# A change to a kernel

A Trainium2 kernel in raw Bass for eight cores. Each change is traced through the code before it is run; then its result is given, and at the end why.

## The inputs

From the reference program:

~~~python
kernel_name = 'mk_recurrent_d1_jaxref_2048_3093e5'
def setup_inputs(seed: int = 0):
    np.random.seed(seed)
    _w = jnp.asarray
    def _L0_attn_setup():
        import jax, jax.numpy as jnp
        import numpy as np
        D_MODEL = 2048
        N_STATE = 256
        RANK = 64
        LEVELS = int(np.log2(N_STATE))
        B, S = (4, 4096)
        def _apply_butterfly(state, A_factors):
            b, s, n = state.shape
            x = state.reshape((b, s) + (2,) * LEVELS)
            for lvl in range(LEVELS):
                ax = 2 + lvl
                x = jnp.moveaxis(jnp.tensordot(x, A_factors[lvl], axes=[[ax], [0]]), -1, ax)
            return x.reshape(b, s, n)
        key = jax.random.key(seed)
        ks = jax.random.split(key, 7)
        u = jax.random.normal(ks[0], (B, S, D_MODEL), dtype=jnp.float32)
        A_factors = jax.random.normal(ks[1], (LEVELS, 2, 2), dtype=jnp.float32)
        A_factors = A_factors / jnp.linalg.norm(A_factors, axis=-1, keepdims=True)
        W_b_rank = jax.random.normal(ks[2], (D_MODEL, RANK), dtype=jnp.float32) * (1.0 / np.sqrt(D_MODEL))
        W_b_state = jax.random.normal(ks[3], (RANK, N_STATE), dtype=jnp.float32) * (1.0 / np.sqrt(RANK))
        W_c_rank = jax.random.normal(ks[4], (N_STATE, RANK), dtype=jnp.float32) * (1.0 / np.sqrt(N_STATE))
        W_c_model = jax.random.normal(ks[5], (RANK, D_MODEL), dtype=jnp.float32) * (1.0 / np.sqrt(RANK))
        D_vec = jax.random.normal(ks[6], (D_MODEL,), dtype=jnp.float32) * 0.02
        return {'u': u, 'A_factors': A_factors, 'W_b_rank': W_b_rank, 'W_b_state': W_b_state, 'W_c_rank': W_c_rank, 'W_c_model': W_c_model, 'D_vec': D_vec}
    _L0_attn_in = _L0_attn_setup()
    def _L0_ffn_setup():
        import jax, jax.numpy as jnp
        import numpy as np
        QMAX = 127.0
        QMIN = -128.0
        key = jax.random.key(seed)
        k1, k2, k3 = jax.random.split(key, 3)
        B, N, D, O = (4, 4096, 2048, 2048)
        x = jax.random.normal(k1, (B, N, D), dtype=jnp.float32)
        weight = jax.random.normal(k2, (O, D), dtype=jnp.float32)
        bias = jax.random.normal(k3, (O,), dtype=jnp.float32)
        return {'x': x, 'weight': weight, 'bias': bias}
    _L0_ffn_in = _L0_ffn_setup()
    _d = {
        "L0_attn_u": _L0_attn_in["u"],
        "L0_attn_A_factors": _L0_attn_in["A_factors"],
        "L0_attn_W_b_rank": _L0_attn_in["W_b_rank"],
        "L0_attn_W_b_state": _L0_attn_in["W_b_state"],
        "L0_attn_W_c_rank": _L0_attn_in["W_c_rank"],
        "L0_attn_W_c_model": _L0_attn_in["W_c_model"],
        "L0_attn_D_vec": _L0_attn_in["D_vec"],
        "L0_ffn_weight": _L0_ffn_in["weight"],
        "L0_ffn_bias": _L0_ffn_in["bias"],
    }
    _x0 = _d["L0_attn_u"]
    _d["L0_attn_u"] = jax.random.normal(jax.random.fold_in(jax.random.key(seed), 1), (8, 4096, 2048), dtype=_x0.dtype)
    del _x0
    return _d
~~~

## The kernel

This version passes the check below.

~~~python
import numpy as np
import concourse.bass as bass
import concourse.mybir as mybir
from concourse.bass_utils import run_bass_kernel_spmd
from contextlib import ExitStack
F32 = mybir.dt.float32
F16 = mybir.dt.float16
ALU = mybir.AluOpType
AX = mybir.AxisListType
ACT = mybir.ActivationFunctionType
C = 32
NT = 16
D = 2048
EPS = 1e-5
M32 = float(1.5 * 2.0 ** 23)
M16 = 1536.0
NU = 6
NX = 4
SR = 8
NS = 4
NM, VS, QM, PW, RP, XS, A2 = 0, 1, 2, 3, 5, 7, 8
def ring(i, n):
    return 16 * (i // n + 1)
def build():
    nc = bass.Bass("TRN2", target_bir_lowering=False,
                   detect_race_conditions=False)
    u_h = nc.dram_tensor("u", [C * 128, D], F32, kind="ExternalInput").ap()
    A_h = nc.dram_tensor("A", [8, 2, 2], F32, kind="ExternalInput").ap()
    wbr_h = nc.dram_tensor("Wbr", [D, 64], F32, kind="ExternalInput").ap()
    wbs_h = nc.dram_tensor("Wbs", [64, 256], F32, kind="ExternalInput").ap()
    wcr_h = nc.dram_tensor("Wcr", [256, 64], F32, kind="ExternalInput").ap()
    wcm_h = nc.dram_tensor("Wcm", [64, D], F32, kind="ExternalInput").ap()
    dv_h = nc.dram_tensor("Dv", [D], F32, kind="ExternalInput").ap()
    wff_h = nc.dram_tensor("Wff", [D, D], F32, kind="ExternalInput").ap()
    bias_h = nc.dram_tensor("bias", [D], F32, kind="ExternalInput").ap()
    out_h = nc.dram_tensor("out", [C * 128, D], F32, kind="ExternalOutput").ap()
    with ExitStack() as es:
        sb = lambda n, s, dt=F32: es.enter_context(nc.sbuf_tensor(n, s, dt))
        pes = ExitStack()
        stg = [pes.enter_context(nc.sbuf_tensor(f"stg{i}", [128, D], F32)) for i in range(NS)]
        wq = pes.enter_context(nc.sbuf_tensor("wq", [128, 2, D], F16))
        pes.close()
        y16 = sb("y16", [128, 2, D], F16)
        zs = sb("zs", [128, 2, D], F16)
        xn = sb("xn", [128, 2, D], F16)
        uB5 = sb("ub5", [128, D])
        uB4 = sb("ub4", [128, D])
        ub = [sb(f"ub{i}", [128, D]) for i in range(4)] + [uB4, uB5]
        wT = sb("wT", [128, NT, D], F16)
        drep = sb("drep", [128, D], F16)
        brep = sb("brep", [128, D], F16)
        q32 = sb("q32", [128, D])
        v16 = sb("v16", [128, 2, D], F16)
        xT = sb("xT", [128, NX, NT, 128], F16)
        wbr16 = sb("wbr16", [128, NT, 64], F16)
        wcm16 = sb("wcm16", [128, D], F16)
        z2sb = sb("z2sb", [128, 2, 128], F16)
        stats = sb("stats", [128, SR, 16])
        wstat = sb("wstat", [128, NT, 4])
        exn = sb("exn", [128, 2])
        cst = sb("cst", [128, 1])
        ones32 = sb("ones32", [128, 128])
        ones16 = sb("ones16", [1, 128], F16)
        ident = sb("ident", [128, 128])
        ident16 = sb("ident16", [128, 128], F16)
        abuf = sb("abuf", [1, 32])
        arep = sb("arep", [64, 32])
        wbsA = sb("wbsA", [64, 256])
        wbsB = sb("wbsB", [64, 256])
        wbsT = sb("wbsT", [128, 2, 64])
        wcrS = sb("wcrS", [128, 2, 64])
        wsmT = sb("wsmT", [64, 128])
        wbrS = sb("wbrS", [128, NT, 64])
        ffnps = es.enter_context(nc.psum_tensor("ffnps", [128, D], F32))
        pps = ExitStack()
        tps = pps.enter_context(nc.psum_tensor("tps", [128, 2, NT, 128], F16))
        pps.close()
        zps = es.enter_context(nc.psum_tensor("zps", [128, D], F32))
        sem = lambda n: es.enter_context(nc.semaphore(n))
        ab_ld = sem("ab_ld")
        sm_ld = sem("sm_ld")
        wbr_ld = sem("wbr_ld")
        wcm_ld = sem("wcm_ld")
        row_ld = sem("row_ld")
        w_ld = [sem(f"w_ld{i}") for i in range(NS)]
        u_ld = [sem(f"u_ld{i}") for i in range(NU)]
        x_tr = [sem(f"x_tr{i}") for i in range(NX)]
        o_st = [sem(f"o_st{i}") for i in range(NU)]
        o_last = sem("o_last")
        d_cst = sem("d_cst")
        d_bf = sem("d_bf")
        d_ws = sem("d_ws")
        d_wd = sem("d_wd")
        d_we = sem("d_we")
        d_qm = sem("d_qm")
        d_sm = sem("d_sm")
        d_v = sem("d_v")
        d_rnd = sem("d_rnd")
        d_t = sem("d_t")
        d_s = sem("d_s")
        d_y = sem("d_y")
        d_sg = sem("d_sg")
        d_out = sem("d_out")
        a_pre = sem("a_pre")
        a_wbr = sem("a_wbr")
        a_wq = sem("a_wq")
        a_we = sem("a_we")
        a_sum = sem("a_sum")
        a_sq = sem("a_sq")
        a_xn = sem("a_xn")
        a_z2 = sem("a_z2")
        a_zs = sem("a_zs")
        a_silu = sem("a_silu")
        p_pre = sem("p_pre")
        p_wt = sem("p_wt")
        p_z2 = sem("p_z2")
        p_z3 = sem("p_z3")
        p_ffn = sem("p_ffn")
        g_iota = sem("g_iota")
        g_pow = sem("g_pow")
        block = es.enter_context(nc.Block())
        st = lambda c, k, n=1: stats[:, c % SR, k:k + n]
        L = C - 1
        PARTS = [(0, 1024), (1024, 1536), (1536, 2048)]
        ycount = lambda c, h: 2 * c + h + 1 if c >= 2 else 2 * h + c + 1
        ybank = lambda c, h: h if c >= 2 else c
        zcount = lambda c, h: 4 * (c // 2) + 2 * h + c % 2 + 1
        @block.sync
        def _(sync):
            def uload(c):
                if c >= NU:
                    sync.wait_ge(o_st[c % NU], ring(c - NU, NU))
                sync.dma_start(out=ub[c % NU][:],
                               in_=u_h[c * 128:(c + 1) * 128, :]).then_inc(u_ld[c % NU], 16)
            def transpose(c):
                sync.wait_ge(d_v, c + 1)
                if c >= NX:
                    sync.wait_ge(p_ffn, ycount(c - NX, 1))
                sync.dma_start_transpose(out=xT[:, c % NX, :, :],
                                         in_=v16[:, c % 2, :]).then_inc(x_tr[c % NX], 16)
            sync.wait_ge(w_ld[0], 16)
            uload(0)
            uload(1)
            sync.dma_start(out=ub[3][0:64, :], in_=wcm_h).then_inc(wcm_ld, 16)
            uload(2)
            transpose(0)
            transpose(1)
            sync.wait_ge(a_pre, 6)
            uload(3)
            sync.wait_ge(a_wq, NT)
            sync.wait_ge(p_wt, NT)
            uload(4)
            uload(5)
            transpose(2)
            transpose(3)
            transpose(4)
            transpose(5)
            uload(6)
            uload(7)
            for a in range(4, C - 2, 2):
                if a + 4 < C:
                    uload(a + 4)
                transpose(a + 2)
                transpose(a + 3)
                if a + 5 < C:
                    uload(a + 5)
            for k, (lo, hi) in enumerate(PARTS):
                sync.wait_ge(d_out, L + k + 1)
                sync.dma_start(out=out_h[L * 128:C * 128, lo:hi],
                               in_=ub[L % NU][:, lo:hi]).then_inc(o_last, 16)
            for i in range(NU - 1):
                sync.wait_ge(o_st[(L - NU + 1 + i) % NU], ring(L - NU + 1 + i, NU))
            sync.wait_ge(o_last, 48)
        @block.scalar
        def _(scalar):
            scalar.preload_act_table(ACT.Silu)
            scalar.dma_start(out=abuf[:], in_=A_h.rearrange("a b c -> (a b c)").rearrange(
                "(a b) -> a b", a=1)).then_inc(ab_ld, 16)
            scalar.dma_start(out=wbsA[:], in_=wbs_h).then_inc(sm_ld, 16)
            scalar.dma_start(out=wcrS[:], in_=wcr_h.rearrange("(j p) n -> p j n", p=128)
                             ).then_inc(sm_ld, 16)
            scalar.dma_start(out=wbrS[:], in_=wbr_h.rearrange("(t p) n -> p t n", p=128)
                             ).then_inc(wbr_ld, 16)
            def evict(done, dst, src):
                scalar.wait_ge(p_pre, done)
                scalar.activation(out=dst, in_=src, func=ACT.Identity).then_inc(a_pre, 1)
            def quant(oc):
                scalar.wait_ge(d_ws, 3 * oc + 3)
                if oc >= 2:
                    scalar.wait_ge(p_wt, oc - 1)
                scalar.activation(out=wq[:, oc % 2, :], in_=stg[oc % NS][:], func=ACT.Identity,
                                  scale=wstat[:, oc, 2:3], bias=cst[:, 0:1]).then_inc(a_wq, 1)
            def wevict(oc):
                scalar.wait_ge(p_wt, oc + 1)
                scalar.activation(out=wT[:, 8:16, oc * 128:(oc + 1) * 128],
                                  in_=tps[:, oc % 2, 8:16, :],
                                  func=ACT.Identity).then_inc(a_we, 1)
            def msum(c):
                scalar.wait_ge(u_ld[c % NU], ring(c, NU))
                if c >= 1:
                    scalar.wait_ge(d_qm, c)
                if c >= SR:
                    scalar.wait_ge(d_y, 2 * (c - SR) + 2)
                scalar.activation(out=q32[:], in_=ub[c % NU][:], func=ACT.Identity,
                                  scale=-1.0 / D, accum_out=st(c, NM)).then_inc(a_sum, 1)
            def msquare(c):
                scalar.wait_ge(a_sum, c + 1)
                scalar.activation(out=q32[:], in_=ub[c % NU][:], func=ACT.Square,
                                  bias=st(c, NM), accum_out=st(c, VS)).then_inc(a_sq, 1)
            def moments(c):
                msum(c)
                msquare(c)
            def xnorm(c):
                scalar.wait_ge(d_v, c + 1)
                if c >= 2:
                    scalar.wait_ge(d_s, c - 1)
                scalar.activation(out=xn[:, c % 2, :], in_=v16[:, c % 2, :], func=ACT.Identity,
                                  scale=st(c, XS)).then_inc(a_xn, 1)
            def z2evict(p):
                scalar.wait_ge(p_z2, 2 * p + 2)
                if p >= 2:
                    scalar.wait_ge(p_z3, 4 * (p - 2) + 4)
                scalar.activation(out=z2sb[:, p % 2, :], in_=zps[:, 0:128] if p else ffnps[:, 1024:1152],
                                  func=ACT.Identity).then_inc(a_z2, 1)
            def zevict(c, h):
                if c >= 2:
                    scalar.wait_ge(d_out, c - 1)
                scalar.wait_ge(p_z3, zcount(c, h))
                scalar.activation(out=zs[:, c % 2, h * 1024:(h + 1) * 1024],
                                  in_=zps[:, (c % 2) * 1024:(c % 2 + 1) * 1024], func=ACT.Identity,
                                  scale=st(c, XS)).then_inc(a_zs, 1)
            def silu(c):
                scalar.wait_ge(d_y, ycount(c, 1))
                scalar.activation(out=y16[:, c % 2, :], in_=y16[:, c % 2, :],
                                  func=ACT.Silu).then_inc(a_silu, 1)
            evict(1, arep[:], ffnps[0:64, 0:32])
            evict(2, drep[:], zps[:])
            evict(3, brep[:], ffnps[:])
            evict(4, wbsT[:], ffnps[:, 0:128].rearrange("p (a b) -> p a b", a=2))
            evict(5, wsmT[:], ffnps[0:64, 512:640])
            scalar.wait_ge(d_cst, 7)
            SUM = {2: 0, 4: 1, 8: 2, 11: 3}
            for oc in range(NT):
                if oc in SUM:
                    msum(SUM[oc])
                if oc - 1 in SUM:
                    msquare(SUM[oc - 1])
                quant(oc)
                if oc >= 1:
                    wevict(oc - 1)
                if oc == 5:
                    evict(6, wcm16[:], ffnps[:])
                if oc == 7:
                    scalar.wait_ge(wbr_ld, 16)
                    scalar.activation(out=wbr16[:], in_=wbrS[:], func=ACT.Identity).then_inc(a_wbr, 1)
                if oc == 10:
                    z2evict(0)
            wevict(NT - 1)
            xnorm(0)
            xnorm(1)
            zevict(0, 0)
            zevict(1, 0)
            moments(4)
            zevict(0, 1)
            zevict(1, 1)
            silu(0)
            z2evict(1)
            xnorm(2)
            moments(5)
            xnorm(3)
            for a in range(2, C, 2):
                zevict(a, 0)
                silu(a - 1)
                if a > 2 and a + 3 < C:
                    moments(a + 3)
                zevict(a + 1, 0)
                if a + 4 < C:
                    moments(a + 4)
                zevict(a, 1)
                silu(a)
                zevict(a + 1, 1)
                if a + 2 < C:
                    xnorm(a + 2)
                    z2evict(a // 2 + 1)
                    xnorm(a + 3)
            for k, (lo, hi) in enumerate(PARTS):
                scalar.wait_ge(d_y, 2 * L + k + 1)
                scalar.activation(out=y16[:, L % 2, lo:hi], in_=y16[:, L % 2, lo:hi],
                                  func=ACT.Silu).then_inc(a_silu, 1)
        @block.vector
        def _(vector):
            vector.memset(exn[:], -0.5).then_inc(d_cst, 1)
            vector.memset(ones32[:], 1.0).then_inc(d_cst, 1)
            vector.memset(ones16[:], 1.0).then_inc(d_cst, 1)
            vector.memset(cst[:, 0:1], M16).then_inc(d_cst, 1)
            vector.wait_ge(g_iota, 1)
            vector.tensor_single_scalar(out=ident[:], in_=ident[:], scalar=0.0,
                                        op=ALU.is_equal).then_inc(d_cst, 1)
            vector.wait_ge(d_cst, 5)
            vector.tensor_copy(out=ident16[:], in_=ident[:]).then_inc(d_cst, 1)
            vector.engine_nop().then_inc(d_cst, 1)
            vector.wait_ge(a_pre, 1)
            vector.wait_ge(sm_ld, 32)
            cur, nxt = wbsA, wbsB
            for lvl in range(8):
                s = 2 ** (7 - lvl)
                vsrc = cur.ap().rearrange("p (nb two s) -> p nb two s", two=2, s=s)
                vdst = nxt.ap().rearrange("p (nb two s) -> p nb two s", two=2, s=s)
                for j in range(2):
                    vector.tensor_scalar(out=vdst[:, :, j, :], in0=vsrc[:, :, 1, :],
                                         scalar1=arep[:, 4 * lvl + 2 + j:4 * lvl + 3 + j],
                                         scalar2=None, op0=ALU.mult).then_inc(d_bf, 1)
                for j in range(2):
                    vector.wait_ge(d_bf, 4 * lvl + 1 + j)
                    vector.scalar_tensor_tensor(out=vdst[:, :, j, :], in0=vsrc[:, :, 0, :],
                                                scalar=arep[:, 4 * lvl + j:4 * lvl + j + 1],
                                                in1=vdst[:, :, j, :], op0=ALU.mult,
                                                op1=ALU.add).then_inc(d_bf, 1)
                vector.wait_ge(d_bf, 4 * lvl + 4)
                cur, nxt = nxt, cur
            def wscale(oc):
                vector.wait_ge(w_ld[oc % NS], ring(oc, NS))
                vector.reduce_max(out=wstat[:, oc, 0:1], in_=stg[oc % NS][:], axis=AX.X,
                                  apply_absolute_value=True).then_inc(d_ws, 1)
                vector.wait_ge(d_ws, 3 * oc + 1)
                vector.tensor_scalar(out=wstat[:, oc, 1:2], in0=wstat[:, oc, 0:1], scalar1=1e-8,
                                     scalar2=1.0 / 127.0, op0=ALU.max,
                                     op1=ALU.mult).then_inc(d_ws, 1)
                vector.wait_ge(d_ws, 3 * oc + 2)
                vector.reciprocal(out=wstat[:, oc, 2:3], in_=wstat[:, oc, 1:2]).then_inc(d_ws, 1)
            def wback(oc):
                vector.wait_ge(a_wq, oc + 1)
                vector.tensor_scalar(out=wq[:, oc % 2, :], in0=wq[:, oc % 2, :], scalar1=M16,
                                     scalar2=wstat[:, oc, 1:2], op0=ALU.subtract,
                                     op1=ALU.mult).then_inc(d_wd, 1)
            def wevict(oc):
                vector.wait_ge(p_wt, oc + 1)
                vector.tensor_copy(out=wT[:, 0:8, oc * 128:(oc + 1) * 128],
                                   in_=tps[:, oc % 2, 0:8, :]).then_inc(d_we, 1)
            def rowmax(c):
                vector.wait_ge(a_sq, c + 1)
                vector.reduce_max(out=st(c, QM), in_=q32[:], axis=AX.X).then_inc(d_qm, 1)
                vector.tensor_scalar(out=st(c, PW), in0=st(c, VS), scalar1=127.0 * 127.0 / D,
                                     scalar2=127.0 * 127.0 * EPS, op0=ALU.mult,
                                     op1=ALU.add).then_inc(d_sm, 1)
                vector.wait_ge(d_qm, c + 1)
                vector.wait_ge(d_sm, 4 * c + 1)
                vector.scalar_tensor_tensor(out=st(c, PW + 1), in0=st(c, PW), scalar=1e-24,
                                            in1=st(c, QM), op0=ALU.mult,
                                            op1=ALU.max).then_inc(d_sm, 1)
            def scaled(c):
                vector.wait_ge(g_pow, c + 1)
                vector.tensor_scalar(out=st(c, XS), in0=st(c, PW + 1), scalar1=st(c, RP + 1),
                                     scalar2=st(c, RP), op0=ALU.mult,
                                     op1=ALU.mult).then_inc(d_sm, 1)
                vector.tensor_scalar(out=st(c, A2), in0=st(c, RP + 1), scalar1=127.0,
                                     scalar2=None, op0=ALU.mult).then_inc(d_sm, 1)
                if c >= 2:
                    vector.wait_ge(x_tr[(c - 2) % NX], ring(c - 2, NX))
                    vector.wait_ge(a_xn, c - 1)
                vector.wait_ge(d_sm, 4 * c + 4)
                vector.tensor_scalar(out=v16[:, c % 2, :], in0=ub[c % NU][:], scalar1=st(c, NM),
                                     scalar2=st(c, A2), op0=ALU.add,
                                     op1=ALU.mult).then_inc(d_v, 1)
            def rnd(c):
                vector.wait_ge(p_z2, 2 * (c // 2) + 2)
                sl = xT[:, c % NX, :, :].rearrange("p a b -> p (a b)")
                vector.tensor_scalar(out=sl, in0=sl, scalar1=M32, scalar2=M32, op0=ALU.add,
                                     op1=ALU.subtract).then_inc(d_rnd, 1)
            def yhalf(c, h):
                b = ybank(c, h)
                vector.wait_ge(p_ffn, ycount(c, h))
                if c == 0:
                    vector.wait_ge(a_wq, NT)
                vector.scalar_tensor_tensor(out=y16[:, c % 2, h * 1024:(h + 1) * 1024],
                                            in0=ffnps[:, b * 1024:(b + 1) * 1024],
                                            scalar=st(c, XS),
                                            in1=brep[:, h * 1024:(h + 1) * 1024],
                                            op0=ALU.mult, op1=ALU.add).then_inc(d_y, 1)
            def dterm(c):
                vector.wait_ge(a_xn, c + 1)
                vector.tensor_mul(out=xn[:, c % 2, :], in0=xn[:, c % 2, :],
                                  in1=drep[:]).then_inc(d_t, 1)
            def ssum(c):
                vector.wait_ge(d_t, c + 1)
                vector.wait_ge(a_zs, zcount(c, 1))
                vector.tensor_add(out=zs[:, c % 2, :], in0=zs[:, c % 2, :],
                                  in1=xn[:, c % 2, :]).then_inc(d_s, 1)
            def gate(c):
                vector.wait_ge(a_silu, c + 1)
                vector.wait_ge(d_s, c + 1)
                vector.tensor_mul(out=zs[:, c % 2, :], in0=zs[:, c % 2, :],
                                  in1=y16[:, c % 2, :]).then_inc(d_sg, 1)
                vector.wait_ge(d_sg, c + 1)
                vector.tensor_add(out=ub[c % NU][:], in0=zs[:, c % 2, :],
                                  in1=ub[c % NU][:]).then_inc(d_out, 1)
            for oc in range(NT):
                wscale(oc)
                if oc >= 1:
                    wback(oc - 1)
                if oc >= 2:
                    wevict(oc - 2)
                if oc == 4:
                    rowmax(0)
                if oc == 5:
                    scaled(0)
                if oc == 6:
                    rowmax(1)
                if oc == 7:
                    scaled(1)
                if oc == 10:
                    rowmax(2)
                if oc == 11:
                    rnd(0)
                    rnd(1)
            wback(NT - 1)
            yhalf(0, 0)
            wevict(NT - 2)
            wevict(NT - 1)
            yhalf(1, 0)
            scaled(2)
            rowmax(3)
            dterm(0)
            dterm(1)
            scaled(3)
            yhalf(0, 1)
            rowmax(4)
            ssum(0)
            ssum(1)
            rnd(2)
            rnd(3)
            scaled(4)
            yhalf(1, 1)
            rowmax(5)
            gate(0)
            scaled(5)
            for a in range(2, C, 2):
                b = a + 1
                if a > 2:
                    yhalf(a - 1, 1)
                    if a + 2 < C:
                        scaled(a + 2)
                gate(a - 1)
                yhalf(a, 0)
                if a > 2 and b + 2 < C:
                    rowmax(b + 2)
                dterm(a)
                if a > 2 and b + 2 < C:
                    scaled(b + 2)
                yhalf(a, 1)
                ssum(a)
                dterm(b)
                gate(a)
                yhalf(b, 0)
                if a + 2 < C:
                    rnd(a + 2)
                    rnd(b + 2)
                ssum(b)
                if a + 4 < C:
                    rowmax(a + 4)
            for k, (lo, hi) in enumerate(PARTS):
                if k >= 1:
                    vector.wait_ge(p_ffn, 2 * L + k + 1)
                    vector.scalar_tensor_tensor(out=y16[:, L % 2, lo:hi], in0=ffnps[:, lo:hi],
                                                scalar=st(L, XS), in1=brep[:, lo:hi],
                                                op0=ALU.mult, op1=ALU.add).then_inc(d_y, 1)
                vector.wait_ge(a_silu, L + k + 1)
                vector.wait_ge(d_s, C)
                vector.tensor_mul(out=zs[:, L % 2, lo:hi], in0=zs[:, L % 2, lo:hi],
                                  in1=y16[:, L % 2, lo:hi]).then_inc(d_sg, 1)
                vector.wait_ge(d_sg, L + k + 1)
                vector.tensor_add(out=ub[L % NU][:, lo:hi], in0=zs[:, L % 2, lo:hi],
                                  in1=ub[L % NU][:, lo:hi]).then_inc(d_out, 1)
        @block.tensor
        def _(tensor):
            tensor.wait_ge(ab_ld, 16)
            tensor.wait_ge(d_cst, 7)
            tensor.matmul(ffnps[0:64, 0:32], ones32[0:1, 0:64], abuf[:],
                          start=True, stop=True).then_inc(p_pre, 1)
            tensor.wait_ge(row_ld, 32)
            for og in range(4):
                mm = tensor.matmul(zps[:, og * 512:(og + 1) * 512], ones16[:],
                                   drep[0:1, og * 512:(og + 1) * 512], start=True, stop=True)
                if og == 3:
                    mm.then_inc(p_pre, 1)
            tensor.wait_ge(a_pre, 1)
            for og in range(4):
                mm = tensor.matmul(ffnps[:, og * 512:(og + 1) * 512], ones16[:],
                                   brep[0:1, og * 512:(og + 1) * 512], start=True, stop=True)
                if og == 3:
                    mm.then_inc(p_pre, 1)
            tensor.wait_ge(d_bf, 32)
            tensor.wait_ge(a_pre, 3)
            tensor.transpose(ffnps[0:128, 0:64], wbsA[:, 0:128], ident[0:64, 0:64])
            tensor.transpose(ffnps[0:128, 64:128], wbsA[:, 128:256],
                             ident[0:64, 0:64]).then_inc(p_pre, 1)
            tensor.wait_ge(a_pre, 4)
            for k in range(2):
                col = 512 + 64 * k
                tensor.matmul(ffnps[0:64, col:col + 64], wcrS[:, 0, :], wbsT[:, 0, :],
                              start=True, stop=False)
                mm = tensor.matmul(ffnps[0:64, col:col + 64], wcrS[:, 1, :], wbsT[:, 1, :],
                                   start=False, stop=True)
                if k == 1:
                    mm.then_inc(p_pre, 1)
            def wtile(oc):
                tensor.wait_ge(d_wd, oc + 1)
                if oc >= 2:
                    tensor.wait_ge(d_we, oc - 1)
                    tensor.wait_ge(a_we, oc - 1)
                for t in range(NT):
                    mm = tensor.transpose(tps[:, oc % 2, t, :], wq[:, oc % 2, t * 128:(t + 1) * 128],
                                          ident16[:])
                    if t == NT - 1:
                        mm.then_inc(p_wt, 1)
            def z2(p):
                for c in (2 * p, 2 * p + 1):
                    tensor.wait_ge(x_tr[c % NX], ring(c, NX))
                if p >= 1:
                    tensor.wait_ge(a_zs, 4 * (p - 1) + 4)
                for t in range(NT):
                    for k in range(2):
                        h = 64 * k
                        mm = tensor.matmul(zps[h:h + 64, 0:128] if p else ffnps[h:h + 64, 1024:1152],
                                           wbr16[:, t, :], xT[:, (2 * p + k) % NX, t, :],
                                           start=(t == 0), stop=(t == NT - 1))
                        if t == NT - 1:
                            mm.then_inc(p_z2, 1)
            def z3(p, h):
                if h == 0:
                    tensor.wait_ge(a_z2, p + 1)
                    if p >= 1:
                        tensor.wait_ge(a_zs, 4 * (p - 1) + 4)
                else:
                    tensor.wait_ge(a_zs, 4 * p + 2)
                for j in range(2):
                    og = 2 * h + j
                    for k in range(2):
                        r = 64 * k
                        mm = tensor.matmul(zps[:, (2 * k + j) * 512:(2 * k + j + 1) * 512],
                                           z2sb[r:r + 64, p % 2, :],
                                           wcm16[r:r + 64, og * 512:(og + 1) * 512],
                                           start=True, stop=True)
                        if j == 1:
                            mm.then_inc(p_z3, 1)
            def ffn(c, h, t0=0, t1=NT):
                if t0 == 0:
                    tensor.wait_ge(d_rnd, c + 1)
                    if c >= 2:
                        tensor.wait_ge(d_y, ycount(c - 1, h) if c >= 3 else h + 3)
                    elif h == 1:
                        tensor.wait_ge(d_y, c + 1)
                b = ybank(c, h)
                for t in range(t0, t1):
                    for k in range(2):
                        mm = tensor.matmul(ffnps[:, (2 * b + k) * 512:(2 * b + k + 1) * 512],
                                           xT[:, c % NX, t, :],
                                           wT[:, t, (2 * h + k) * 512:(2 * h + k + 1) * 512],
                                           start=(t == 0), stop=(t == NT - 1))
                        if t == NT - 1 and k == 1:
                            mm.then_inc(p_ffn, 1)
            wtile(0)
            wtile(1)
            wtile(2)
            tensor.wait_ge(a_pre, 5)
            tensor.wait_ge(wcm_ld, 16)
            for og in range(4):
                mm = tensor.matmul(ffnps[:, og * 512:(og + 1) * 512], wsmT[:],
                                   ub[3][0:64, og * 512:(og + 1) * 512], start=True, stop=True)
                if og == 3:
                    mm.then_inc(p_pre, 1)
            for oc in range(3, 10):
                wtile(oc)
            tensor.wait_ge(a_wbr, 1)
            tensor.wait_ge(a_pre, 6)
            z2(0)
            wtile(10)
            tensor.wait_ge(d_we, 8)
            tensor.wait_ge(a_we, 8)
            ffn(0, 0, 0, 5)
            wtile(11)
            ffn(0, 0, 5, 11)
            wtile(12)
            ffn(0, 0, 11, 16)
            wtile(13)
            tensor.wait_ge(a_z2, 1)
            ffn(1, 0, 0, 5)
            wtile(14)
            ffn(1, 0, 5, 10)
            wtile(15)
            ffn(1, 0, 10, 16)
            tensor.wait_ge(d_we, NT)
            tensor.wait_ge(a_we, NT)
            z3(0, 0)
            ffn(0, 1)
            z3(0, 1)
            ffn(1, 1, 0, 8)
            z2(1)
            ffn(1, 1, 8, 16)
            for p in range(1, C // 2):
                a, b = 2 * p, 2 * p + 1
                z3(p, 0)
                ffn(a, 0)
                ffn(a, 1)
                z3(p, 1)
                ffn(b, 0)
                if b + 1 < C:
                    z2(p + 1)
                    ffn(b, 1)
            tensor.wait_ge(d_y, 2 * (L - 1) + 2)
            for og in (2, 3):
                for t in range(NT):
                    mm = tensor.matmul(ffnps[:, og * 512:(og + 1) * 512], xT[:, L % NX, t, :],
                                       wT[:, t, og * 512:(og + 1) * 512],
                                       start=(t == 0), stop=(t == NT - 1))
                    if t == NT - 1:
                        mm.then_inc(p_ffn, 1)
        @block.gpsimd
        def _(gpsimd):
            gpsimd.iota(ident[:], pattern=[[1, 128]], base=0, channel_multiplier=-1,
                        allow_small_or_imprecise_dtypes=True).then_inc(g_iota, 1)
            def wload(oc):
                if oc >= NS:
                    gpsimd.wait_ge(a_wq, oc - NS + 1)
                gpsimd.dma_start(out=stg[oc % NS][:],
                                 in_=wff_h[oc * 128:(oc + 1) * 128, :]).then_inc(w_ld[oc % NS], 16)
            gpsimd.dma_start(out=drep[0:1, :], in_=dv_h.rearrange("(a b) -> a b", a=1)
                             ).then_inc(row_ld, 16)
            gpsimd.dma_start(out=brep[0:1, :], in_=bias_h.rearrange("(a b) -> a b", a=1)
                             ).then_inc(row_ld, 16)
            gpsimd.wait_ge(sm_ld, 32)
            wload(0)
            wload(1)
            wload(2)
            wload(3)
            def power(c):
                gpsimd.wait_ge(d_sm, 4 * c + 2)
                gpsimd.tensor_tensor(out=st(c, RP, 2), in0=st(c, PW, 2), in1=exn[:],
                                     op=ALU.pow).then_inc(g_pow, 1)
            def store(c):
                gpsimd.wait_ge(d_out, c + 1)
                gpsimd.dma_start(out=out_h[c * 128:(c + 1) * 128, :],
                                 in_=ub[c % NU][:]).then_inc(o_st[c % NU], 16)
            gpsimd.wait_ge(d_cst, 7)
            for oc in range(NS, NT):
                wload(oc)
                if oc == 7:
                    power(0)
                if oc == 9:
                    power(1)
                if oc == 14:
                    power(2)
            power(3)
            power(4)
            power(5)
            store(0)
            for a in range(2, C, 2):
                store(a - 1)
                if a > 2 and a + 3 < C:
                    power(a + 3)
                store(a)
                if a + 4 < C:
                    power(a + 4)
    return nc
_CACHED = None
def _get_nc():
    global _CACHED
    if _CACHED is None:
        _CACHED = build()
    return _CACHED
def kernel(L0_attn_u, L0_attn_A_factors, L0_attn_W_b_rank, L0_attn_W_b_state,
           L0_attn_W_c_rank, L0_attn_W_c_model, L0_attn_D_vec, L0_ffn_weight,
           L0_ffn_bias):
    nc = _get_nc()
    f = lambda a: np.ascontiguousarray(np.asarray(a), dtype=np.float32)
    base = {
        "A": f(L0_attn_A_factors), "Wbr": f(L0_attn_W_b_rank),
        "Wbs": f(L0_attn_W_b_state), "Wcr": f(L0_attn_W_c_rank),
        "Wcm": f(L0_attn_W_c_model), "Dv": f(L0_attn_D_vec),
        "Wff": f(L0_ffn_weight), "bias": f(L0_ffn_bias),
    }
    u = f(L0_attn_u)
    in_maps = [dict(base, u=np.ascontiguousarray(u[i])) for i in range(8)]
    res = run_bass_kernel_spmd(nc, in_maps, core_ids=list(range(8)))
    return np.stack([np.asarray(res.results[i]["out"], dtype=np.float32)
                     for i in range(8)], axis=0)
~~~

## The check

Each version is built for the chip and then run in the instruction-level simulator with its race detector on. The run must end, and the outputs must be finite and agree with the reference within bounds. A version can fail by a data race, a semaphore race, a deadlock, NaN or inf, wrong values, a read of memory that it has not written, or a refusal by the build. The simulator fills memory that was never written with NaN and refuses most reads of bytes that still belong to an earlier tile.

## Change 1, to the kernel above

~~~diff
--- before.py
+++ after.py
@@ -150,9 +150,9 @@
             sync.wait_ge(a_wq, NT)
             sync.wait_ge(p_wt, NT)
             uload(4)
-            uload(5)
             transpose(2)
             transpose(3)
+            uload(5)
             transpose(4)
             transpose(5)
             uload(6)
@@ -267,10 +267,12 @@
             z2evict(1)
             xnorm(2)
             moments(5)
+            silu(1)
             xnorm(3)
             for a in range(2, C, 2):
                 zevict(a, 0)
-                silu(a - 1)
+                if a > 2:
+                    silu(a - 1)
                 if a > 2 and a + 3 < C:
                     moments(a + 3)
                 zevict(a + 1, 0)
@@ -417,12 +419,12 @@
             yhalf(0, 0)
             wevict(NT - 2)
             wevict(NT - 1)
+            rowmax(3)
+            scaled(2)
             yhalf(1, 0)
-            scaled(2)
-            rowmax(3)
+            scaled(3)
             dterm(0)
             dterm(1)
-            scaled(3)
             yhalf(0, 1)
             rowmax(4)
             ssum(0)
@@ -431,8 +433,9 @@
             rnd(3)
             scaled(4)
             yhalf(1, 1)
+            gate(0)
             rowmax(5)
-            gate(0)
+            gate(1)
             scaled(5)
             for a in range(2, C, 2):
                 b = a + 1
@@ -440,7 +443,7 @@
                     yhalf(a - 1, 1)
                     if a + 2 < C:
                         scaled(a + 2)
-                gate(a - 1)
+                    gate(a - 1)
                 yhalf(a, 0)
                 if a > 2 and b + 2 < C:
                     rowmax(b + 2)
~~~

### Trace

1. The hunks, in order.
 - Sync: `uload(5)` moves behind `transpose(2)` and `transpose(3)`. It touches `ub[5]`, `u_ld[5]`, `d_v` and `x_tr`.
 - Scalar: `silu(1)` moves from trip a=2 to between `moments(5)` and `xnorm(3)`. It touches `y16[:, 1, :]`, `d_y` and `a_silu`; the loop call gets `if a > 2`.
 - Vector, first: `rowmax(3)` goes ahead of `scaled(2)`, both ahead of `yhalf(1, 0)`; `scaled(3)` goes ahead of `dterm(0)`. These touch `stats`, `v16`, `d_qm`, `d_sm`, `d_v` and `d_y`.
 - Vector, second: `gate(0)` goes ahead of `rowmax(5)`, and `gate(1)` is added before `scaled(5)`. These touch `zs`, `ub` and `d_out`.
 - Vector loop: `gate(a - 1)` moves inside `if a > 2`.

2. Sync. `uload(5)` now sits behind `sync.wait_ge(d_v, 3)` and `sync.wait_ge(d_v, 4)`. Its overlay guards, `sync.wait_ge(a_wq, NT)` and `sync.wait_ge(p_wt, NT)`, still come earlier in the same stream, so the staging and `wq` bytes under `ub5` are done with. The first reader is `msum(5)`, which waits `u_ld[5]` at `ring(5, 6)` = 16. Does anything before `scaled(3)` need `ub[5]`? `moments(5)` on scalar comes after `xnorm(2)`, which needs only `d_v` 3, and `scaled(3)` needs `a_xn` 2 from `xnorm(1)`. No cycle follows from this move.

3. Scalar. `silu(1)` waits `d_y` at `ycount(1, 1)` = 2·1+1+1 = 4. The fourth half is `yhalf(1, 1)`, behind `scaled(4)` on vector. `scaled(4)` needs `a_xn` 3, which `xnorm(2)` gives before `silu(1)`. `yhalf(1, 1)` needs `p_ffn` 4; `z2(1)` in front of that product's second half needs `transpose(3)`, which follows from `d_v` 4 and not from `xnorm(3)`. It closes. For trips a>2 the sequence is unchanged, so each `silu` is still issued once.

4. Vector, first hunk: do the counters of `d_sm` survive the swap? Only `rowmax` and `scaled` increment `d_sm`, two each, all from the vector stream. By the weight loop the order is `rowmax(0)`, `scaled(0)`, `rowmax(1)`, `scaled(1)`, `rowmax(2)`. That gives 2, 4, 6, 8, 10.

5. In the old order `scaled(2)` took the count to 12, and then the first `tensor_scalar` of `rowmax(3)` made it 13. That matches `vector.wait_ge(d_sm, 4 * c + 1)` at c=3, which is 13.

6. In the new order `rowmax(3)` starts at 10. Its entry wait `a_sq` 4 is met, because `SUM = {2: 0, 4: 1, 8: 2, 11: 3}` places `msquare(3)` at oc=12, and `msum(3)` needs only `d_qm` 3 from `rowmax(2)`. `reduce_max` raises `d_qm` to 4, and the `tensor_scalar` into `st(3, PW)` raises `d_sm` to 11. The wait `d_qm` at `c + 1` = 4 passes. The next line waits `d_sm` at 13.

7. Can anyone else supply the missing two? The remaining increments are the `scalar_tensor_tensor` behind this very wait and the two of `scaled(2)`, which follows `rowmax(3)` in the same stream. Gpsimd `power(c)` only waits on `d_sm` and increments `g_pow`. The value stays at 11 and vector never goes on.

8. Does vector get that far? `yhalf(0, 0)` needs `p_ffn` 1, from `ffn(0, 0)` ending before `wtile(13)`; its rounding input `rnd(0)` was issued at oc=11. `wevict(14)` and `wevict(15)` need `p_wt` 15 and 16. Tensor reaches them: `wtile(15)` waits `d_wd` 16 from `wback(15)`, issued before `yhalf(0, 0)`, and `d_we` 14 and `a_we` 14 come from earlier evictions. So vector does arrive at `rowmax(3)`.

9. The others then stop. Gpsimd `power(3)` waits `d_sm` 14. Sync `transpose(2)` waits `d_v` 3, which `scaled(2)` never issues. Tensor's `z2(1)` waits for `x_tr[2]`. The end waits on `d_out` are never met.

10. Second vector hunk, briefly. `gate(1)` would need `a_silu` 2 and `d_s` 2, and `silu(1)` precedes it through `yhalf(1, 1)`. `rowmax(5)` would find 20+1 = 21, as `4 * 5 + 1` asks. `d_out` still rises in the order of c. These would hold, but are not reached.

11. Weighing: the swap of `rowmax(3)` and `scaled(2)` makes vector wait for 13 with 11 available, on every schedule. No earlier race or wrong read was found. The forecast is a hang.

Verdict before the run: it deadlocks (chance of passing: 2 in 100).

### Result

The version deadlocked.

~~~text
DeadlockException: Deadlock detected!
simulate(): machine quiescent with 5 timeline(s) still parked — deadlock:
  Core 0: DVE waits for an instruction of its own.
  Core 0: DVE is stuck at I-1160 (EventSemaphore, just before kernel.py:350): d_sm (Sem132) is 11 and must be >= 13. DVE I-1161 (TensorScalarPtr, kernel.py:350) would add 1, but comes 1 instruction after this wait, on the same engine; 116 more instructions would add to it.
  Core 0: ACT is stuck at I-351 (EventSemaphore, just before kernel.py:234): d_y (Sem137) is 1 and must be >= 3. DVE I-1170 (TensorScalarPtr, kernel.py:377) would add 1, but comes 10 instructions after I-1160, where DVE is stuck; 63 more instructions would add to it.
  Core 0: SP is stuck at I-60 (EventSemaphore, just before kernel.py:139): d_v (Sem133) is 2 and must be >= 3. DVE I-1168 (TensorScalarPtr, kernel.py:364) would add 1, but comes 8 instructions after I-1160, where DVE is stuck; 29 more instructions would add to it.
  Core 0: PL is stuck at I-5344 (EventSemaphore, just before kernel.py:641): d_sm (Sem132) is 11 and must be >= 14. DVE I-1161 (TensorScalarPtr, kernel.py:350) would add 1, but comes 1 instruction after I-1160, where DVE is stuck; 116 more instructions would add to it.
  Core 0: PE is stuck at I-2541 (EventSemaphore, just before kernel.py:559): d_y (Sem137) is 1 and must be >= 2. DVE I-1170 (TensorScalarPtr, kernel.py:377) would add 1, but comes 10 instructions after I-1160, where DVE is stuck; 63 more instructions would add to it.
~~~

## Trying a fix

Steps 6 and 7 found this fault: DVE's `d_sm` is 11 and must be >= 13 inside `rowmax(3)`, while the missing two increments belong to `scaled(2)` behind it. A repair can issue `scaled(2)` first; both can stay ahead of `yhalf(1, 0)`, so the hoist survives and no count is loosened.

~~~diff
--- before.py
+++ after.py
@@ -420,6 +420,6 @@
             wevict(NT - 2)
             wevict(NT - 1)
+            scaled(2)
             rowmax(3)
-            scaled(2)
             yhalf(1, 0)
             scaled(3)
~~~

`d_sm` then runs 10, 12, 13, 14, and `scaled(3)`, `rowmax(4)`, `scaled(4)`, `rowmax(5)` find 14, 16, 18, 20. `scaled(2)` now precedes `yhalf(1, 0)`, but its `a_xn` 1 comes from `xnorm(0)`, which needs no `d_y`. The risk is the early `silu(1)` and `gate(1)`: `yhalf(1, 1)` needs `a_xn` 3, given before `silu(1)`, and `xnorm(3)` precedes `scaled(5)`'s need of `a_xn` 4. No cycle or lost guard shows. Chance of passing: 94 in 100.

The patched version passed the check.

The run confirms the order `scaled(2)`, `rowmax(3)` and ends without a hang or a reported race; the patched version was not run on a chip. The patch cures the fault, since `scaled(2)` is again issued before `rowmax(3)`, and every `d_sm` wait keeps its constant. It gives up one part of the change, `rowmax(3)` ahead of `scaled(2)`. The moves of `silu(1)`, `gate(1)` and `uload(5)` ran together, so none is proven alone.

## Why change 1 failed

The deciding rule comes from the code and the message: a wait cannot be met by increments queued behind it on its own engine. Before the change `scaled(c)` always preceded `rowmax(c + 1)`, which the constant `4 * c + 1` assumes. A chip would hang too, since the Trainium skill's PSUM page calls VectorE's queue strict FIFO (not run).

The trace in hindsight. Steps 5 to 7 decided it, and their counts of `d_sm` and `d_qm` hold.

Step 7 is loose: "The remaining increments are the `scalar_tensor_tensor` behind this very wait and the two of `scaled(2)`" leaves out later calls; the message counts 1 plus 116 more, all behind the wait too.

Step 2 is wrong that `xnorm(2)` "needs only `d_v` 3": it also waits `d_s` at 1, from `ssum(0)`. That call follows `scaled(3)` on vector, so no cycle comes of it. By the sizes in declaration order `ub5` lies over `stg[3]`, and the `wq` bytes lie under `ub4`; the guards cover both. Step 6 likewise leaves out that `msum(3)` waits `u_ld[3]`, which `uload(3)` supplies earlier.

Step 8's arrival at `rowmax(3)` is confirmed by the stuck point and by `d_y` at 1. Step 9's `power(3)` at 14 and `transpose(2)` at 3 are confirmed. Its `z2(1)` waiting for `x_tr[2]` is not: PE parks earlier, where `ffn(1, 1, 0, 8)` waits `d_y` at 2, and never reaches `z2(1)`.

The patched version keeps step 10's `gate(1)`, step 3's `silu(1)` and step 2's `uload(5)` where the change put them, and it passes, which settles that order for the simulator. Step 10's value of 21 in `rowmax(5)` holds there too, because `scaled(2)` and `rowmax(3)` together add four in either order.

To carry over. When calls that share one counting semaphore are reordered on an engine, recompute the value at each wait whose constant assumes the old order, and check that the missing increments are not queued behind that wait on the same engine.
